# A change to a kernel

A Trainium2 kernel in Tile. Each change is traced through the code before it is run; then its result is given, and at the end why.

## The inputs

From the reference program:

~~~python
kernel_name = 'mk_cond_seq_d1_seqx_r2_a9e13e'
_drawn_inputs = setup_inputs
def setup_inputs(seed: int=0):
    np.random.seed(seed)
    _w = jnp.asarray
    def _rec_inputs():
        import jax
        import jax.numpy as jnp
        _rk = jax.random.key(seed)
        x = 7.22e-05 + 1 * jax.random.normal(jax.random.fold_in(_rk, 1), (2, 2048, 512), jnp.float32)
        _lenS = 2048 - jax.random.randint(jax.random.fold_in(_rk, 7), (2,), 0, max(1, 2048 // 4) + 1, jnp.int32)
        _lenS2 = 2048 - jax.random.randint(jax.random.fold_in(_rk, 8), (2,), 0, max(1, 2048 // 4) + 1, jnp.int32)
        cond_1024 = 0.0061147 + 1.02565 * jax.random.normal(jax.random.fold_in(_rk, 11), (2, 512), jnp.float32)
        return (x, cond_1024)
    x, cond_1024 = _rec_inputs()
    def _L0_cond_setup():
        import jax, jax.numpy as jnp
        import numpy as np
        DIM = 512
        FF_MULT = 2
        EPS = 1e-06
        def _ln(x):
            mu = jnp.mean(x, axis=-1, keepdims=True)
            var = jnp.mean(jnp.square(x - mu), axis=-1, keepdims=True)
            return (x - mu) * jax.lax.rsqrt(var + EPS)
        key = jax.random.key(seed)
        ks = jax.random.split(key, 12)
        b, n, d = (4, 1024, DIM)
        h = FF_MULT * d
        s = lambda fan_in: 1.0 / np.sqrt(fan_in)
        return {'x': jax.random.normal(ks[0], (b, n, d), jnp.float32), 't': jax.random.normal(ks[1], (b, d), jnp.float32), 'ada_w': jax.random.normal(ks[2], (d, 6 * d), jnp.float32) * s(d), 'ada_b': jnp.zeros((6 * d,), jnp.float32), 'ssm_w1': jax.random.normal(ks[3], (d, d), jnp.float32) * s(d), 'ssm_b1': jnp.zeros((d,), jnp.float32), 'ssm_w2': jax.random.normal(ks[4], (d, d), jnp.float32) * s(d), 'ssm_b2': jnp.zeros((d,), jnp.float32), 'ff_w1': jax.random.normal(ks[5], (d, h), jnp.float32) * s(d), 'ff_b1': jnp.zeros((h,), jnp.float32), 'ff_w2': jax.random.normal(ks[6], (h, d), jnp.float32) * s(h), 'ff_b2': jnp.zeros((d,), jnp.float32)}
    _L0_cond_all = _L0_cond_setup()
    _L0_cond_in = {k: v for k, v in _L0_cond_all.items() if k in ('ada_w', 'ada_b', 'ssm_w1', 'ssm_b1', 'ssm_w2', 'ssm_b2', 'ff_w1', 'ff_b1', 'ff_w2', 'ff_b2')}
    del _L0_cond_all
    return {'x': x, 'cond_1024': cond_1024, 'L0_cond_ada_w': _L0_cond_in['ada_w'], 'L0_cond_ada_b': _L0_cond_in['ada_b'], 'L0_cond_ssm_w1': _L0_cond_in['ssm_w1'], 'L0_cond_ssm_b1': _L0_cond_in['ssm_b1'], 'L0_cond_ssm_w2': _L0_cond_in['ssm_w2'], 'L0_cond_ssm_b2': _L0_cond_in['ssm_b2'], 'L0_cond_ff_w1': _L0_cond_in['ff_w1'], 'L0_cond_ff_b1': _L0_cond_in['ff_b1'], 'L0_cond_ff_w2': _L0_cond_in['ff_w2'], 'L0_cond_ff_b2': _L0_cond_in['ff_b2']}
def setup_inputs(seed=0):
    import zlib
    import numpy as np
    out = dict(_drawn_inputs(seed))
    spreads = {'L0_cond_ada_b': (0.0, 0.1),
     'L0_cond_ssm_b1': (0.0, 0.1),
     'L0_cond_ssm_b2': (0.0, 0.1),
     'L0_cond_ff_b1': (0.0, 0.1),
     'L0_cond_ff_b2': (0.0, 0.1)}
    factors = {}
    for name, (base, spread) in spreads.items():
        noise = np.random.default_rng([zlib.crc32(name.encode()), seed]).standard_normal(out[name].shape)
        drawn = base * np.exp(spread * noise) if base else spread * noise
        out[name] = jnp.asarray(drawn.astype(out[name].dtype))
    for name, factor in factors.items():
        out[name] = (out[name] * factor).astype(out[name].dtype)
    return out
~~~

## The kernel

This version passes the check below.

~~~python
from contextlib import ExitStack
import concourse.bass as bass
import concourse.tile as tile
from concourse import mybir
from concourse._compat import with_exitstack
from concourse.masks import make_identity
F32 = mybir.dt.float32
AF = mybir.ActivationFunctionType
ALU = mybir.AluOpType
EPS = 1e-06
@with_exitstack
def kernel_body(
    ctx: ExitStack,
    tc: tile.TileContext,
    x: bass.AP,
    cond: bass.AP,
    ada_w: bass.AP,
    ada_b: bass.AP,
    w1: bass.AP,
    b1: bass.AP,
    w2: bass.AP,
    b2: bass.AP,
    fw1: bass.AP,
    fb1: bass.AP,
    fw2: bass.AP,
    fb2: bass.AP,
    out: bass.AP,
):
    nc = tc.nc
    P = 128
    B, N, D = x.shape
    H = fw1.shape[1]
    KD = D // P
    KH = H // P
    C = 4
    TB = C * P
    NBLK = B * N // TB
    PER_B = N // TB
    NADA = ada_w.shape[1] // D
    const = ctx.enter_context(tc.tile_pool(name="const", bufs=1))
    adap = ctx.enter_context(tc.tile_pool(name="ada", bufs=4))
    xp = ctx.enter_context(tc.tile_pool(name="x", bufs=4))
    work = ctx.enter_context(tc.tile_pool(name="work", bufs=1))
    small = ctx.enter_context(tc.tile_pool(name="small", bufs=3))
    ps_t = ctx.enter_context(tc.tile_pool(name="ps_t", bufs=2, space=bass.MemoryType.PSUM))
    ps_h = ctx.enter_context(tc.tile_pool(name="ps_h", bufs=3, space=bass.MemoryType.PSUM))
    ps_o = ctx.enter_context(tc.tile_pool(name="ps_o", bufs=3, space=bass.MemoryType.PSUM))
    x_blk = x.flatten_outer_dims().rearrange("(i p c) d -> i p c d", p=P, c=C)
    out_blk = out.flatten_outer_dims().rearrange("(i p c) d -> i p c d", p=P, c=C)
    R_COND, R_ADA = 0, B * KD
    R_B1 = R_ADA + NADA * KD
    R_FB1 = R_B1 + KD
    ROWS = R_FB1 + KH
    rows = const.tile([ROWS, P], F32, tag="rows", name="rows")
    nc.sync.dma_start(out=rows[R_COND:R_ADA, :], in_=cond.rearrange("b (k p) -> (b k) p", p=P))
    nc.sync.dma_start(out=rows[R_ADA:R_B1, :], in_=ada_b.rearrange("(k p) -> k p", p=P))
    nc.sync.dma_start(out=rows[R_B1:R_FB1, :], in_=b1.rearrange("(k p) -> k p", p=P))
    nc.sync.dma_start(out=rows[R_FB1:ROWS, :], in_=fb1.rearrange("(k p) -> k p", p=P))
    xs = {}
    def load_x(i):
        xs[i] = xp.tile([P, C, D], F32, tag="x", name=f"x_{i}")
        nc.sync.dma_start(out=xs[i], in_=x_blk[i])
    ada = {}
    def load_ada(g):
        ada[g] = adap.tile([P, KD, D], F32, tag="ada", name=f"ada_{g}")
        nc.sync.dma_start(
            out=ada[g], in_=ada_w[:, g * D : (g + 1) * D].rearrange("(k p) n -> p k n", p=P)
        )
    def load_w(name, w):
        t = const.tile([P, w.shape[0] // P, w.shape[1]], F32, tag=name, name=name)
        nc.sync.dma_start(out=t, in_=w.rearrange("(k p) n -> p k n", p=P))
        return t
    def load_row(name, row):
        t = const.tile([P, D], F32, tag=name, name=name)
        nc.sync.dma_start(out=t, in_=row.unsqueeze(0).to_broadcast([P, D]))
        return t
    load_x(0)
    load_ada(0)
    load_ada(1)
    w1_sb = load_w("w1", w1)
    load_ada(2)
    gb_bc = {2: load_row("gb_msa", ada_b[2 * D : 3 * D])}
    w2_sb = load_w("w2", w2)
    b2_bc = load_row("b2_bc", b2)
    load_x(1)
    load_ada(3)
    fw1_sb = load_w("fw1", fw1)
    load_ada(4)
    load_ada(5)
    gb_bc[5] = load_row("gb_mlp", ada_b[5 * D : 6 * D])
    fw2_sb = load_w("fw2", fw2)
    fb2_bc = load_row("fb2_bc", fb2)
    load_x(2)
    ident = const.tile([P, P], F32, tag="ident", name="ident")
    make_identity(nc, ident)
    colsT = const.tile([P, ROWS], F32, tag="colsT", name="colsT")
    pt = ps_t.tile([P, 512], F32, tag="t", name="rowsT")
    nc.tensor.transpose(pt[:, :ROWS], rows, ident[:ROWS, :ROWS])
    nc.vector.tensor_copy(colsT, pt[:, :ROWS])
    b1T = colsT[:, R_B1:R_FB1]
    fb1T = colsT[:, R_FB1:ROWS]
    siluT = const.tile([P, KD, B], F32, tag="siluT", name="siluT")
    nc.scalar.activation(
        siluT.rearrange("p k b -> p b k"),
        colsT[:, R_COND:R_ADA].rearrange("p (b k) -> p b k", b=B),
        AF.Silu,
    )
    silu_bc = const.tile([P, KD * B, P], F32, tag="silu_bc", name="silu_bc")
    nc.vector.tensor_copy(
        silu_bc,
        siluT.rearrange("p k b -> p (k b)").unsqueeze(2).to_broadcast([P, KD * B, P]),
    )
    def modulation(g0):
        m = const.tile([P, 2 * KD, B], F32, tag=f"mod_{g0}", name=f"mod_{g0}")
        pm = ps_t.tile([P, 512], F32, tag="t", name=f"pmod_{g0}")
        pv = pm[:, : 2 * KD * B].rearrange("p (j b) -> p j b", b=B)
        for j in range(2 * KD):
            g, n = g0 + j // KD, j % KD
            for k in range(KD):
                nc.tensor.matmul(
                    pv[:, j, :],
                    ada[g][:, k, n * P : (n + 1) * P],
                    siluT[:, k, :],
                    start=(k == 0),
                    stop=(k == KD - 1),
                )
        bias = colsT[:, R_ADA + g0 * KD : R_ADA + (g0 + 2) * KD]
        nc.vector.tensor_tensor(
            m, pv, bias.unsqueeze(2).to_broadcast([P, 2 * KD, B]), ALU.add
        )
        nc.vector.tensor_scalar(m[:, KD:, :], m[:, KD:, :], 1.0, None, ALU.add)
        return m
    def gates(g):
        found = []
        for b in range(B):
            pg = ps_o.tile([P, D], F32, tag="o", name=f"pgate_{g}_{b}")
            for k in range(KD):
                nc.tensor.matmul(
                    pg, silu_bc[:, k * B + b, :], ada[g][:, k, :], start=(k == 0), stop=(k == KD - 1)
                )
            t = const.tile([P, D], F32, tag=f"gate_{g}_{b}", name=f"gate_{g}_{b}")
            nc.vector.tensor_tensor(t, pg, gb_bc[g], ALU.add)
            found.append(t)
        return found
    def norm(i, which):
        xt = xs[i]
        st = small.tile([P, C, nc.vector.BN_STATS_DIM], F32, tag="st", name=f"st{which}_{i}")
        mv = small.tile([P, C, nc.vector.BN_AGGR_DIM], F32, tag="mv", name=f"mv{which}_{i}")
        for c in range(C):
            nc.vector.bn_stats(st[:, c, :], xt[:, c, :])
            nc.vector.bn_aggr(mv[:, c, :], st[:, c, :])
        ve = small.tile([P, C], F32, tag="ve", name=f"ve{which}_{i}")
        nc.vector.tensor_scalar(ve, mv[:, :, 1], EPS, None, ALU.add)
        sd = small.tile([P, C], F32, tag="sd", name=f"sd{which}_{i}")
        nc.scalar.activation(sd, ve, AF.Sqrt)
        r = small.tile([P, C], F32, tag="r", name=f"r{which}_{i}")
        nc.vector.reciprocal(r, sd)
        e = small.tile([P, C], F32, tag="e", name=f"e{which}_{i}")
        nc.vector.tensor_tensor(e, r, r, ALU.mult)
        nc.vector.tensor_tensor(e, e, ve, ALU.mult)
        nc.vector.tensor_scalar(e, e, -0.5, 1.5, ALU.mult, ALU.add)
        rstd = small.tile([P, C], F32, tag="rstd", name=f"rstd{which}_{i}")
        nc.vector.tensor_tensor(rstd, r, e, ALU.mult)
        xn = work.tile([P, C, D], F32, tag="xn", name=f"xn{which}_{i}", bufs=2)
        for c in range(C):
            nc.vector.tensor_scalar(
                xn[:, c, :], xt[:, c, :], mv[:, c, 0:1], rstd[:, c : c + 1], ALU.subtract, ALU.mult
            )
        return xn
    def modulated(i, which, xn, mod):
        b = i // PER_B
        nT = work.tile([P, KD, TB], F32, tag=f"nT{which}", name=f"nT{which}_{i}")
        for k in range(KD):
            pt = ps_t.tile([P, TB], F32, tag="t", name=f"pt{which}_{i}_{k}")
            for c in range(C):
                nc.tensor.transpose(
                    pt[:, c * P : (c + 1) * P], xn[:, c, k * P : (k + 1) * P], ident
                )
            shift, scale = mod[:, k, b : b + 1], mod[:, KD + k, b : b + 1]
            if k % 2 == 0:
                nc.vector.tensor_scalar(nT[:, k, :], pt, scale, shift, ALU.mult, ALU.add)
            else:
                nc.scalar.activation(nT[:, k, :], pt, AF.Identity, bias=shift, scale=scale)
        return nT
    def hidden(i, which, nT, w, bT, func):
        K = w.shape[2] // P
        hT = work.tile([P, K, TB], F32, tag=f"hT{which}", name=f"hT{which}_{i}")
        for m in range(K):
            ph = ps_h.tile([P, TB], F32, tag="h", name=f"ph{which}_{i}_{m}")
            for k in range(KD):
                nc.tensor.matmul(
                    ph, w[:, k, m * P : (m + 1) * P], nT[:, k, :], start=(k == 0), stop=(k == KD - 1)
                )
            nc.scalar.activation(hT[:, m, :], ph, func, bias=bT[:, m : m + 1])
        return hT
    def residual(i, which, hT, w, b_bc, gate, slots, add):
        K = w.shape[1]
        for c in slots:
            po = ps_o.tile([P, D], F32, tag="o", name=f"po{which}_{i}_{c}")
            for k in range(K):
                nc.tensor.matmul(
                    po, hT[:, k, c * P : (c + 1) * P], w[:, k, :], start=(k == 0), stop=(k == K - 1)
                )
            t = work.tile([P, D], F32, tag="res", name=f"res{which}_{i}_{c}", bufs=3)
            nc.vector.tensor_tensor(t, po, b_bc, ALU.add)
            nc.gpsimd.tensor_tensor(t, t, gate[i // PER_B], ALU.mult)
            add.tensor_tensor(xs[i][:, c, :], xs[i][:, c, :], t, ALU.add)
    def store(i, half):
        s = slice(half * C // 2, (half + 1) * C // 2)
        nc.sync.dma_start(out=out_blk[i][:, s, :], in_=xs[i][:, s, :])
    mod_msa = modulation(0)
    n1 = modulated(0, 1, norm(0, 1), mod_msa)
    n2 = mod_mlp = gate_msa = gate_mlp = None
    for i in range(-1, NBLK):
        nxt, h1 = i + 1 < NBLK, None
        if i >= 0 and i + 3 < NBLK:
            load_x(i + 3)
        if nxt:
            h1 = hidden(i + 1, 1, n1, w1_sb, b1T, AF.Gelu)
        if gate_msa is None:
            gate_msa = gates(2)
        if i >= 0:
            h2 = hidden(i, 2, n2, fw1_sb, fb1T, AF.Gelu_apprx_tanh)
        if nxt:
            residual(i + 1, 1, h1, w2_sb, b2_bc, gate_msa, range(C), nc.vector)
            xn2 = norm(i + 1, 2)
        if i + 2 < NBLK:
            xn1 = norm(i + 2, 1)
        if mod_mlp is None:
            mod_mlp = modulation(3)
            gate_mlp = gates(5)
        if i >= 0:
            residual(i, 2, h2, fw2_sb, fb2_bc, gate_mlp, range(C // 2), nc.gpsimd)
            store(i, 0)
        if i + 2 < NBLK:
            n1 = modulated(i + 2, 1, xn1, mod_msa)
        if i >= 0:
            residual(i, 2, h2, fw2_sb, fb2_bc, gate_mlp, range(C // 2, C), nc.gpsimd)
            store(i, 1)
        if nxt:
            n2 = modulated(i + 1, 2, xn2, mod_mlp)
_INS = [
    "x",
    "cond_1024",
    "L0_cond_ada_w",
    "L0_cond_ada_b",
    "L0_cond_ssm_w1",
    "L0_cond_ssm_b1",
    "L0_cond_ssm_w2",
    "L0_cond_ssm_b2",
    "L0_cond_ff_w1",
    "L0_cond_ff_b1",
    "L0_cond_ff_w2",
    "L0_cond_ff_b2",
]
_OUTS = [((2, 2048, 512), "float32")]
def kernel(**inputs):
    import numpy as _np
    import concourse.bacc as _bacc
    import concourse.tile as _tile
    from concourse import mybir as _mybir
    from concourse.bass_utils import run_bass_kernel_spmd as _run
    nc = _bacc.Bacc("TRN2", target_bir_lowering=False, num_devices=1)
    arrays, args = {}, []
    for name in _INS:
        a = _np.ascontiguousarray(inputs[name])
        arrays[f"in_{name}_dram"] = a
        args.append(
            nc.dram_tensor(
                f"in_{name}_dram", a.shape, _mybir.dt.from_np(a.dtype), kind="ExternalInput"
            ).ap()
        )
    for i, (shape, dtype) in enumerate(_OUTS):
        dt = _mybir.dt.from_np(_np.dtype(dtype))
        args.append(nc.dram_tensor(f"out_{i}_dram", shape, dt, kind="ExternalOutput").ap())
    with _tile.TileContext(nc) as tc:
        kernel_body(tc, *args)
    r = _run(nc, [arrays], core_ids=[0])
    got = tuple(r.results[0][f"out_{i}_dram"] for i in range(len(_OUTS)))
    return got[0]
~~~

## The check

Each version is built for the chip and then run in the instruction-level simulator with its race detector on. The run must end, and the outputs must be finite and agree with the reference within bounds. A version can fail by a data race, a semaphore race, a deadlock, NaN or inf, wrong values, a read of memory that it has not written, or a refusal by the build. The simulator fills memory that was never written with NaN and refuses most reads of bytes that still belong to an earlier tile. Tile gives a tile its slot at its first write; tiles of one tag take their slots in the order in which the code first writes them, while other ready work may be reordered; a deadlock over slots is found when the kernel is built.

## Change 1, to the kernel above

~~~diff
--- before.py
+++ after.py
@@ -34,17 +34,18 @@
     KH = H // P
     C = 4
     TB = C * P
+    HT = TB // 2
     NBLK = B * N // TB
     PER_B = N // TB
     NADA = ada_w.shape[1] // D
     const = ctx.enter_context(tc.tile_pool(name="const", bufs=1))
-    adap = ctx.enter_context(tc.tile_pool(name="ada", bufs=4))
-    xp = ctx.enter_context(tc.tile_pool(name="x", bufs=4))
+    big = ctx.enter_context(tc.tile_pool(name="big", bufs=8))
+    sums = ctx.enter_context(tc.tile_pool(name="sums", bufs=5))
     work = ctx.enter_context(tc.tile_pool(name="work", bufs=1))
     small = ctx.enter_context(tc.tile_pool(name="small", bufs=3))
     ps_t = ctx.enter_context(tc.tile_pool(name="ps_t", bufs=2, space=bass.MemoryType.PSUM))
-    ps_h = ctx.enter_context(tc.tile_pool(name="ps_h", bufs=3, space=bass.MemoryType.PSUM))
-    ps_o = ctx.enter_context(tc.tile_pool(name="ps_o", bufs=3, space=bass.MemoryType.PSUM))
+    ps_g = ctx.enter_context(tc.tile_pool(name="ps_g", bufs=2, space=bass.MemoryType.PSUM))
+    ctx.enter_context(tc.manual_schedule(engines={mybir.EngineType.PE}))
     x_blk = x.flatten_outer_dims().rearrange("(i p c) d -> i p c d", p=P, c=C)
     out_blk = out.flatten_outer_dims().rearrange("(i p c) d -> i p c d", p=P, c=C)
     R_COND, R_ADA = 0, B * KD
@@ -56,22 +57,24 @@
     nc.sync.dma_start(out=rows[R_ADA:R_B1, :], in_=ada_b.rearrange("(k p) -> k p", p=P))
     nc.sync.dma_start(out=rows[R_B1:R_FB1, :], in_=b1.rearrange("(k p) -> k p", p=P))
     nc.sync.dma_start(out=rows[R_FB1:ROWS, :], in_=fb1.rearrange("(k p) -> k p", p=P))
+    def big_tile(name):
+        return big.tile([P, KD, D], F32, tag="big", name=name)
     xs = {}
     def load_x(i):
-        xs[i] = xp.tile([P, C, D], F32, tag="x", name=f"x_{i}")
+        xs[i] = big_tile(f"x_{i}")
         nc.sync.dma_start(out=xs[i], in_=x_blk[i])
     ada = {}
     def load_ada(g):
-        ada[g] = adap.tile([P, KD, D], F32, tag="ada", name=f"ada_{g}")
+        ada[g] = big_tile(f"ada_{g}")
         nc.sync.dma_start(
             out=ada[g], in_=ada_w[:, g * D : (g + 1) * D].rearrange("(k p) n -> p k n", p=P)
         )
-    def load_w(name, w):
-        t = const.tile([P, w.shape[0] // P, w.shape[1]], F32, tag=name, name=name)
+    def load_w(name, w, t=None):
+        if t is None:
+            t = const.tile([P, w.shape[0] // P, w.shape[1]], F32, tag=name, name=name)
         nc.sync.dma_start(out=t, in_=w.rearrange("(k p) n -> p k n", p=P))
         return t
-    def load_row(name, row):
-        t = const.tile([P, D], F32, tag=name, name=name)
+    def load_row(t, row):
         nc.sync.dma_start(out=t, in_=row.unsqueeze(0).to_broadcast([P, D]))
         return t
     load_x(0)
@@ -79,18 +82,17 @@
     load_ada(1)
     w1_sb = load_w("w1", w1)
     load_ada(2)
-    gb_bc = {2: load_row("gb_msa", ada_b[2 * D : 3 * D])}
+    brows = big_tile("brows")
+    gb_bc = {2: load_row(brows[:, 0, :], ada_b[2 * D : 3 * D])}
     w2_sb = load_w("w2", w2)
-    b2_bc = load_row("b2_bc", b2)
+    b2_bc = load_row(brows[:, 1, :], b2)
     load_x(1)
     load_ada(3)
     fw1_sb = load_w("fw1", fw1)
     load_ada(4)
-    load_ada(5)
-    gb_bc[5] = load_row("gb_mlp", ada_b[5 * D : 6 * D])
+    gb_bc[5] = load_row(brows[:, 2, :], ada_b[5 * D : 6 * D])
     fw2_sb = load_w("fw2", fw2)
-    fb2_bc = load_row("fb2_bc", fb2)
-    load_x(2)
+    fb2_bc = load_row(brows[:, 3, :], fb2)
     ident = const.tile([P, P], F32, tag="ident", name="ident")
     make_identity(nc, ident)
     colsT = const.tile([P, ROWS], F32, tag="colsT", name="colsT")
@@ -105,7 +107,7 @@
         colsT[:, R_COND:R_ADA].rearrange("p (b k) -> p b k", b=B),
         AF.Silu,
     )
-    silu_bc = const.tile([P, KD * B, P], F32, tag="silu_bc", name="silu_bc")
+    silu_bc = sums.tile([P, KD * B, P], F32, tag="s", name="silu_bc")
     nc.vector.tensor_copy(
         silu_bc,
         siluT.rearrange("p k b -> p (k b)").unsqueeze(2).to_broadcast([P, KD * B, P]),
@@ -133,15 +135,81 @@
     def gates(g):
         found = []
         for b in range(B):
-            pg = ps_o.tile([P, D], F32, tag="o", name=f"pgate_{g}_{b}")
+            pg = ps_g.tile([P, D], F32, tag="x", name=f"pgate_{g}_{b}")
             for k in range(KD):
                 nc.tensor.matmul(
                     pg, silu_bc[:, k * B + b, :], ada[g][:, k, :], start=(k == 0), stop=(k == KD - 1)
                 )
-            t = const.tile([P, D], F32, tag=f"gate_{g}_{b}", name=f"gate_{g}_{b}")
+            t = work.tile([P, D], F32, tag="gate", name=f"gate_{g}_{b}", bufs=3)
             nc.vector.tensor_tensor(t, pg, gb_bc[g], ALU.add)
             found.append(t)
         return found
+    def quarters(lo, hi, a, b):
+        return {"11": lo[:, :, a], "12": hi[:, :, a], "21": lo[:, :, b], "22": hi[:, :, b]}
+    def sums_of_first(q, s, eng, eng2=None):
+        eng2 = eng2 or eng
+        eng.tensor_tensor(s[1], q["11"], q["21"], ALU.subtract)
+        eng.tensor_tensor(q["21"], q["21"], q["22"], ALU.add)
+        eng2.tensor_tensor(s[0], q["21"], q["11"], ALU.subtract)
+        eng2.tensor_tensor(s[2], q["12"], s[0], ALU.subtract)
+    def sums_of_second(q, s, eng, eng2=None):
+        eng2 = eng2 or eng
+        eng.tensor_tensor(s[1], q["22"], q["12"], ALU.subtract)
+        eng.tensor_tensor(q["12"], q["12"], q["11"], ALU.subtract)
+        eng2.tensor_tensor(s[0], q["22"], q["12"], ALU.subtract)
+        eng2.tensor_tensor(s[2], q["21"], s[0], ALU.subtract)
+    def first_operands(q, s):
+        return {"P1": q["11"], "P2": q["12"], "P3": s[2], "P4": q["22"], "P5": q["21"], "P6": s[0], "P7": s[1]}
+    def second_operands(q, s):
+        return {"P1": q["11"], "P2": q["21"], "P3": q["22"], "P4": s[2], "P5": q["12"], "P6": s[0], "P7": s[1]}
+    def weight_of_first(name, w_sb):
+        K, M = w_sb.shape[1], w_sb.shape[2]
+        s = const.tile([P, 3, K // 2, M // 2], F32, tag=f"{name}_s", name=f"{name}_s")
+        lo, hi = w_sb[:, : K // 2, :], w_sb[:, K // 2 :, :]
+        q = quarters(lo, hi, slice(0, M // 2), slice(M // 2, M))
+        s = [s[:, j] for j in range(3)]
+        sums_of_first(q, s, nc.vector)
+        return first_operands(q, s)
+    w2_s, fw2_s = [
+        const.tile([P, 3, w.shape[0] // P // 2, D // 2], F32, tag=f"{n}_s", name=f"{n}_s")
+        for n, w in (("w2", w2), ("fw2", fw2))
+    ]
+    def weight_of_second(w_sb, s, gate, eng):
+        K = w_sb.shape[1]
+        for k in range(K):
+            eng.tensor_tensor(w_sb[:, k, :], w_sb[:, k, :], gate, ALU.mult)
+        lo, hi = w_sb[:, : K // 2, :], w_sb[:, K // 2 :, :]
+        q = {
+            "11": lo[:, :, : D // 2],
+            "12": lo[:, :, D // 2 :],
+            "21": hi[:, :, : D // 2],
+            "22": hi[:, :, D // 2 :],
+        }
+        s = [s[:, j] for j in range(3)]
+        sums_of_second(q, s, eng)
+        return second_operands(q, s)
+    ORDER = ("P1", "P2", "P6", "P5", "P7", "P3", "P4")
+    BANK = {"P1": "y", "P6": "y", "P7": "y", "P4": "y", "P2": "x", "P5": "v", "P3": "v"}
+    def group(name, kdim, lhs, rhs, after):
+        ps = {}
+        for p in ORDER:
+            b = BANK[p]
+            fresh = b not in ps
+            if fresh:
+                ps[b] = ps_g.tile([P, 2, HT], F32, tag=b, name=f"p{b}_{name}")
+            for j in range(2):
+                for k in range(kdim):
+                    nc.tensor.matmul(
+                        ps[b][:, j, :],
+                        lhs(p, j, k),
+                        rhs(p, j, k),
+                        start=(fresh and j == 0 and k == 0),
+                        stop=(p in ("P2", "P3", "P4") and k == kdim - 1),
+                        skip_group_check=True,
+                    )
+            after(p, ps)
+    def tmp(name):
+        return work.tile([P, 2, HT], F32, tag="tmp", name=name, bufs=4)
     def norm(i, which):
         xt = xs[i]
         st = small.tile([P, C, nc.vector.BN_STATS_DIM], F32, tag="st", name=f"st{which}_{i}")
@@ -161,81 +229,184 @@
         nc.vector.tensor_scalar(e, e, -0.5, 1.5, ALU.mult, ALU.add)
         rstd = small.tile([P, C], F32, tag="rstd", name=f"rstd{which}_{i}")
         nc.vector.tensor_tensor(rstd, r, e, ALU.mult)
-        xn = work.tile([P, C, D], F32, tag="xn", name=f"xn{which}_{i}", bufs=2)
+        return mv, rstd
+    def modulated(i, which, stats, mod):
+        b = i // PER_B
+        mv, rstd = stats
+        xn = []
         for c in range(C):
+            t = work.tile([P, D], F32, tag="xn", name=f"xn{which}_{i}_{c}", bufs=4)
             nc.vector.tensor_scalar(
-                xn[:, c, :], xt[:, c, :], mv[:, c, 0:1], rstd[:, c : c + 1], ALU.subtract, ALU.mult
+                t, xs[i][:, c, :], mv[:, c, 0:1], rstd[:, c : c + 1], ALU.subtract, ALU.mult
             )
-        return xn
-    def modulated(i, which, xn, mod):
-        b = i // PER_B
-        nT = work.tile([P, KD, TB], F32, tag=f"nT{which}", name=f"nT{which}_{i}")
+            xn.append(t)
+        nT = big_tile(f"nT{which}_{i}")
         for k in range(KD):
             pt = ps_t.tile([P, TB], F32, tag="t", name=f"pt{which}_{i}_{k}")
             for c in range(C):
                 nc.tensor.transpose(
-                    pt[:, c * P : (c + 1) * P], xn[:, c, k * P : (k + 1) * P], ident
+                    pt[:, c * P : (c + 1) * P], xn[c][:, k * P : (k + 1) * P], ident
                 )
             shift, scale = mod[:, k, b : b + 1], mod[:, KD + k, b : b + 1]
             if k % 2 == 0:
                 nc.vector.tensor_scalar(nT[:, k, :], pt, scale, shift, ALU.mult, ALU.add)
             else:
                 nc.scalar.activation(nT[:, k, :], pt, AF.Identity, bias=shift, scale=scale)
-        return nT
-    def hidden(i, which, nT, w, bT, func):
-        K = w.shape[2] // P
-        hT = work.tile([P, K, TB], F32, tag=f"hT{which}", name=f"hT{which}_{i}")
-        for m in range(K):
-            ph = ps_h.tile([P, TB], F32, tag="h", name=f"ph{which}_{i}_{m}")
-            for k in range(KD):
-                nc.tensor.matmul(
-                    ph, w[:, k, m * P : (m + 1) * P], nT[:, k, :], start=(k == 0), stop=(k == KD - 1)
-                )
-            nc.scalar.activation(hT[:, m, :], ph, func, bias=bT[:, m : m + 1])
-        return hT
-    def residual(i, which, hT, w, b_bc, gate, slots, add):
-        K = w.shape[1]
-        for c in slots:
-            po = ps_o.tile([P, D], F32, tag="o", name=f"po{which}_{i}_{c}")
-            for k in range(K):
-                nc.tensor.matmul(
-                    po, hT[:, k, c * P : (c + 1) * P], w[:, k, :], start=(k == 0), stop=(k == K - 1)
-                )
-            t = work.tile([P, D], F32, tag="res", name=f"res{which}_{i}_{c}", bufs=3)
-            nc.vector.tensor_tensor(t, po, b_bc, ALU.add)
-            nc.gpsimd.tensor_tensor(t, t, gate[i // PER_B], ALU.mult)
-            add.tensor_tensor(xs[i][:, c, :], xs[i][:, c, :], t, ALU.add)
+        s = sums.tile([P, 3, KD // 2, HT], F32, tag="s", name=f"nS{which}_{i}")
+        s = [s[:, j] for j in range(3)]
+        lo, hi = nT[:, : KD // 2, :], nT[:, KD // 2 :, :]
+        q = {"11": lo[:, :, :HT], "12": lo[:, :, HT:], "21": hi[:, :, :HT], "22": hi[:, :, HT:]}
+        sums_of_second(q, s, nc.gpsimd)
+        return second_operands(q, s)
+    def hidden(i, which, rhs, wops, bT, func, lo, hi, g):
+        m0 = 2 * g
+        half = bT.shape[1] // 2
+        tmps = {}
+        name = f"h{which}_{i}_{g}"
+        def bias(r):
+            cols = bT[:, r * half + m0 : r * half + m0 + 2]
+            return cols.unsqueeze(2).to_broadcast([P, 2, HT])
+        def act(dst, r, src, col):
+            nc.scalar.activation(dst[:, m0 : m0 + 2, col * HT : (col + 1) * HT], src, func)
+        def after(p, ps):
+            if p == "P1":
+                tmps["s1"] = tmp(f"s1{name}")
+                nc.vector.tensor_tensor(tmps["s1"], ps["y"], bias(0), ALU.add)
+            elif p == "P2":
+                nc.vector.tensor_tensor(tmps["s1"], ps["x"], tmps["s1"], ALU.add)
+                act(lo, 0, tmps["s1"], 0)
+            elif p == "P6":
+                tmps["u2"] = tmp(f"u2{name}")
+                nc.vector.tensor_tensor(tmps["u2"], ps["y"], bias(0), ALU.add)
+            elif p == "P5":
+                tmps["s5"] = tmp(f"s5{name}")
+                nc.vector.tensor_tensor(tmps["s5"], ps["v"], bias(1), ALU.add)
+            elif p == "P7":
+                nc.vector.tensor_tensor(tmps["s5"], ps["y"], tmps["s5"], ALU.add)
+                act(hi, 1, tmps["s5"], 1)
+            elif p == "P3":
+                nc.vector.tensor_tensor(tmps["u2"], ps["v"], tmps["u2"], ALU.add)
+                act(lo, 0, tmps["u2"], 1)
+            else:
+                for j in range(2):
+                    nc.scalar.activation(
+                        hi[:, m0 + j, :HT], ps["y"][:, j, :], func, bias=bT[:, half + m0 + j : half + m0 + j + 1]
+                    )
+        group(
+            name,
+            KD // 2,
+            lambda p, j, k: wops[p][:, k, (m0 + j) * P : (m0 + j + 1) * P],
+            lambda p, j, k: rhs[p][:, k, :],
+            after,
+        )
+    def add_bias(i, gb):
+        for c in range(C):
+            nc.gpsimd.tensor_tensor(xs[i][:, c, :], xs[i][:, c, :], gb, ALU.add)
+    def residual(i, which, hops, wops, kdim):
+        xt = xs[i]
+        F = D // 2
+        q = {
+            "11": xt[:, 0:2, :F],
+            "12": xt[:, 0:2, F:],
+            "21": xt[:, 2:4, :F],
+            "22": xt[:, 2:4, F:],
+        }
+        name = f"o{which}_{i}"
+        add = lambda o, a, b: nc.vector.tensor_tensor(o, a, b, ALU.add)
+        def after(p, ps):
+            if p == "P1":
+                add(q["11"], ps["y"], q["11"])
+            elif p == "P2":
+                add(q["11"], ps["x"], q["11"])
+            elif p == "P6":
+                add(q["12"], ps["y"], q["12"])
+            elif p == "P5":
+                add(q["22"], ps["v"], q["22"])
+            elif p == "P7":
+                add(q["22"], ps["y"], q["22"])
+            elif p == "P3":
+                add(q["12"], ps["v"], q["12"])
+            else:
+                add(q["21"], ps["y"], q["21"])
+        group(
+            name,
+            kdim,
+            lambda p, j, k: hops(p, j, k),
+            lambda p, j, k: wops[p][:, k, :],
+            after,
+        )
     def store(i, half):
         s = slice(half * C // 2, (half + 1) * C // 2)
         nc.sync.dma_start(out=out_blk[i][:, s, :], in_=xs[i][:, s, :])
+    def first_ops(i):
+        hA = big_tile(f"hA_{i}")
+        lo, hi = hA[:, : KD // 2, :], hA[:, KD // 2 :, :]
+        hidden(i, 1, n1, w1_ops, b1T, AF.Gelu, lo, hi, 0)
+        s = sums.tile([P, 3, KD // 2, HT], F32, tag="s", name=f"hSA_{i}")
+        s = [s[:, j] for j in range(3)]
+        q = quarters(lo, hi, slice(0, HT), slice(HT, TB))
+        sums_of_first(q, s, nc.gpsimd)
+        ops = first_operands(q, s)
+        return lambda p, j, k: ops[p][:, k, j * P : (j + 1) * P]
+    def second_ops(i):
+        lo, hi = big_tile(f"hClo_{i}"), big_tile(f"hChi_{i}")
+        parts = []
+        for g in range(KH // 4):
+            hidden(i, 2, n2, fw1_ops, fb1T, AF.Gelu_apprx_tanh, lo, hi, g)
+            s = sums.tile([P, 3, 2, HT], F32, tag="s", name=f"hSC_{i}_{g}")
+            s = [s[:, j] for j in range(3)]
+            q = quarters(lo[:, 2 * g : 2 * g + 2, :], hi[:, 2 * g : 2 * g + 2, :], slice(0, HT), slice(HT, TB))
+            sums_of_first(q, s, nc.gpsimd)
+            parts.append(first_operands(q, s))
+        return lambda p, j, k: parts[k // 2][p][:, k % 2, j * P : (j + 1) * P]
+    def gate_bias(gate, row, name):
+        t = work.tile([P, D], F32, tag="gb", name=name, bufs=2)
+        if row.space == bass.MemoryType.DRAM:
+            row = load_row(t, row)
+        nc.gpsimd.tensor_tensor(t, gate, row, ALU.mult)
+        return t
+    w1_ops = weight_of_first("w1", w1_sb)
     mod_msa = modulation(0)
     n1 = modulated(0, 1, norm(0, 1), mod_msa)
     n2 = mod_mlp = gate_msa = gate_mlp = None
+    w2_ops = fw2_ops = fw1_ops = gb2 = gfb2 = None
     for i in range(-1, NBLK):
-        nxt, h1 = i + 1 < NBLK, None
-        if i >= 0 and i + 3 < NBLK:
-            load_x(i + 3)
+        nxt, h1, h2 = i + 1 < NBLK, None, None
         if nxt:
-            h1 = hidden(i + 1, 1, n1, w1_sb, b1T, AF.Gelu)
+            h1 = first_ops(i + 1)
+        if i >= 0:
+            h2 = second_ops(i)
         if gate_msa is None:
             gate_msa = gates(2)
-        if i >= 0:
-            h2 = hidden(i, 2, n2, fw1_sb, fb1T, AF.Gelu_apprx_tanh)
+            load_ada(5)
         if nxt:
-            residual(i + 1, 1, h1, w2_sb, b2_bc, gate_msa, range(C), nc.vector)
+            b = (i + 1) // PER_B
+            if (i + 1) % PER_B == 0:
+                if b:
+                    load_w("w2", w2, w2_sb)
+                w2_ops = weight_of_second(w2_sb, w2_s, gate_msa[b], nc.gpsimd)
+                gb2 = gate_bias(gate_msa[b], b2 if b else b2_bc, f"gb2_{b}")
+            add_bias(i + 1, gb2)
+            residual(i + 1, 1, h1, w2_ops, KD // 2)
             xn2 = norm(i + 1, 2)
         if i + 2 < NBLK:
-            xn1 = norm(i + 2, 1)
+            if i >= 0:
+                load_x(i + 2)
+            n1 = modulated(i + 2, 1, norm(i + 2, 1), mod_msa)
         if mod_mlp is None:
+            fw1_ops = weight_of_first("fw1", fw1_sb)
             mod_mlp = modulation(3)
             gate_mlp = gates(5)
         if i >= 0:
-            residual(i, 2, h2, fw2_sb, fb2_bc, gate_mlp, range(C // 2), nc.gpsimd)
+            b = i // PER_B
+            if i % PER_B == 0:
+                if b:
+                    load_w("fw2", fw2, fw2_sb)
+                fw2_ops = weight_of_second(fw2_sb, fw2_s, gate_mlp[b], nc.gpsimd)
+                gfb2 = gate_bias(gate_mlp[b], fb2 if b else fb2_bc, f"gfb2_{b}")
+            add_bias(i, gfb2)
+            residual(i, 2, h2, fw2_ops, KH // 2)
             store(i, 0)
-        if i + 2 < NBLK:
-            n1 = modulated(i + 2, 1, xn1, mod_msa)
-        if i >= 0:
-            residual(i, 2, h2, fw2_sb, fb2_bc, gate_mlp, range(C // 2, C), nc.gpsimd)
             store(i, 1)
         if nxt:
             n2 = modulated(i + 1, 2, xn2, mod_mlp)
~~~

### Trace

**Step 1. Hunks in order.**
- Pools: `ada` and `x` merge into `big` (8 slots, tag "big"). `sums` has 5 slots. `ps_h` and `ps_o` become `ps_g` (2 slots for each of tags x, y, v). PE gets `manual_schedule`.
- Loads: x, ada and a new `brows` use `big`. `load_ada(5)` and `load_x(2)` move into the loop. `load_w` and `load_row` may take a target.
- `silu_bc` moves to `sums`; gates move to `work` tag "gate", 3 slots.
- New: quarter sums and operands, `weight_of_first`, `weight_of_second`, `group`, `tmp`.
- `norm` returns statistics; `modulated` normalises into four "xn" tiles, writes `nT` in `big` and its sums.
- `hidden` and `residual` use seven products; `add_bias` and `gate_bias` are new.
- Loop: new order, weights rebuilt for batch 1 at i=3 (`w2`) and i=4 (`fw2`).

**Step 2. Does it fit?** SBUF bytes per partition:
- const: w1 8192, w2 8192, fw1 16384, fw2 16384, sums 6144+6144+12288+12288, and about 1376 for rows, ident, colsT, siluT and mods: 87392.
- big: 8 × 8192 = 65536. sums: 5 × 6144 = 30720.
- work: gate 6144, xn 8192, tmp 8192, gb 4096 = 26624.
- small: 3 × 288 = 864.

The total is 211136. The Trainium skill's SBUF page gives about 208 KiB usable, leaving about 1.7 KiB. PSUM: 2 for `ps_t` plus 6 for `ps_g` is exactly 8 banks, and `[P, 2, HT]` fp32 is 2048 bytes, one bank.

**Step 3. Can the `big` slots deadlock, with PE held to code order?** First writes fill 8: x0, ada0, ada1, ada2, brows, x1, ada3, ada4.
- `modulation(0)` frees ada0 and ada1; nT1_0 and hA_0 take them (8 live). After `hidden`, nT1_0 frees; `gates(2)` frees ada2; ada5 takes one. Residual 0 frees hA_0; nT1_1 enters. `modulation(3)` and `gates(5)` free ada3, ada4, ada5; nT2_0 enters. Live: x0, x1, brows, nT1_1, nT2_0.
- i=0: hA_1, hClo_0, hChi_0 make 8 even with nothing freed. nT1_1, nT2_0 and hA_1 free before x_2 and nT1_2 need slots. `gfb2` ends brows.
- Middle trip i=3: x3, x4, nT1_4, nT2_3, hA_4, hClo, hChi is 7, so x5 can take the eighth slot, then nT1_5 reuses a slot of nT1_4, nT2_3 or hA_4.
- i=7: only x7, nT2_7, hClo, hChi.

No write needs a slot whose last reader stands later in PE order.

**Step 4. Other rings.** sums: silu_bc, nS1_0, hSA_0, nS1_1 peak below 5, and silu_bc ends at `gates(5)`. At i=0, nS1_1, nS2_0, hSA_1, hSC_0_0, hSC_0_1 are five at most, and nS1_2 follows freed ones. Gate: four tiles in three slots; gate_5_1 needs gate_2_0, whose last reads, `weight_of_second(w2_sb, ...)` and `gate_bias`, come earlier in i=-1. gb: gb2_1 at i=3 needs gb2_0, last read by `add_bias(3)` at i=2; gfb2_1 at i=4 needs gfb2_0, last read at i=3. tmp: three per group, all consumed inside it. Statistics: mv2 lives across one mv1, with three slots.

**Step 5. Is the algebra right?** First operand: s1 = A11−A21, q21 becomes A21+A22, s0 = that − A11, s2 = A12 − s0. Second: s1 = B22−B12, q12 becomes B12−B11, s0 = B22−q12, s2 = B21−s0, the negated usual term, so P4 is added. Products: P5 = (A21+A22)(B12−B11), P6 = s0·s0, P7 = s1·s1, P3 = s2·B22, P4 = A22·s2. Required: C11 = P1+P2, C12 = P1+P6+P5+P3, C21 = P1+P6+P7+P4, C22 = P1+P6+P7+P5.

Bank y holds P1, then P1+P6, then +P7, then +P4; v holds P5, then P5+P3. In `hidden`, s1 reads y after P1 and adds x; u2 reads y after P6 and later adds v; s5 reads v after P5 and adds y after P7; the last reads y. All four match. `residual` adds the same terms into x in place, and each quarter gets its complete sum.

**Step 6. Are quarters oriented correctly?** lhsT is k by m, so A12 is the second k half at the first m half: `"12": hi[:, :, a]` agrees. B12 is first k half, second columns: `lo[:, :, HT:]` agrees. hidden rows: w1 half is 2 chunks, one group; fw1 half is 4, g = 0 and 1, m0 = 0 and 2, reaching column 512 of a 512 half. In `residual`, j selects chunk 0 or 1 of a 256-token half, matching `xt[:, 0:2, :F]`. For FF, k = 0..3 maps to `parts[k // 2]`, index k % 2, with fw2's `lo` four chunks. Bias columns `r * half + m0` agree.

**Step 7. Written bits.** `start=(fresh and j == 0 and k == 0)`: is j=1's first matmul safe? The skill's PSUM page says the first flag clears bits over the whole bank, so j=1 overwrites at k=0 and adds at k=1. P6 starts with bits set and adds, as wanted. The reads of y and v between products are synchronised reads of a partial sum, which that page allows; Tile orders the next matmul after each read in the same tile. No second group shares the bank while it is live.

**Step 8. In-place weights and residual.** `w1_ops` is built once; q21 is overwritten and thereafter used only as P5. For batch 1 `load_w("w2", w2, w2_sb)` restores raw w2 before gating, after residual(3,1); fw2 reloads at i=4 after residual(3,2). The folded form is x + gate·b + h·(w·gate), equal to the old one. `gate_bias` at b=1 loads t from DRAM, then multiplies in place, so the released brows is not read.

`modulated(i + 1, 2, xn2, mod_mlp)` now reads x late: x_{i+1} was last changed by residual(i+1,1), and `add_bias(i+1, gfb2)` comes only next trip. Likewise x_{i+2} is unmodified at its first normalisation.

**Step 9. Operand legality and names.** GpSimd touches only SBUF tiles. Each VectorE add has at most one PSUM input. Every compute operand starts at partition 0. `fw1_ops` is set at i=-1 before second_ops(0); `fw2_ops` at i=0. Whether `row.space`, `skip_group_check` and `manual_schedule` behave as their names suggest is not shown by the printed lines.

**Step 10. Weighing.** No fault has been found. The riskiest new access is the partial-sum sharing of bank y, closed by the single `start` on the fresh bank and by the reads in `after`. The remaining risks are the narrow SBUF margin and builder options out of sight. The forecast is a pass.

Verdict before the run: it passes the check (chance of passing: 87 in 100).

### Result

The version passed the check.

## Why change 1 passed

A near version deadlocked:

~~~text
DeadlockException: Deadlock detected!
Tile xn1_0_3_196 (needed by I-197, InstTensorScalarPtr from kernel.py::236) is waiting for a slot of tag 'xn' of pool 'work' (bufs=3); all of that tag's slots are held by xn1_0_0_190, xn1_0_1_192, xn1_0_2_194.
If the tiles on a line above must be live at the same time, raise bufs= for their tag or give some of them another tag.
  line 446, in kernel: with _tile.TileContext(nc) as tc:
~~~

From that version to this one:

~~~diff
--- before.py
+++ after.py
@@ -91,5 +91,4 @@
     fw1_sb = load_w("fw1", fw1)
     load_ada(4)
-    load_ada(5)
     gb_bc[5] = load_row(brows[:, 2, :], ada_b[5 * D : 6 * D])
     fw2_sb = load_w("fw2", fw2)
@@ -211,5 +210,5 @@
             after(p, ps)
     def tmp(name):
-        return work.tile([P, 2, HT], F32, tag="tmp", name=name, bufs=5)
+        return work.tile([P, 2, HT], F32, tag="tmp", name=name, bufs=4)
     def norm(i, which):
         xt = xs[i]
@@ -231,14 +230,15 @@
         rstd = small.tile([P, C], F32, tag="rstd", name=f"rstd{which}_{i}")
         nc.vector.tensor_tensor(rstd, r, e, ALU.mult)
+        return mv, rstd
+    def modulated(i, which, stats, mod):
+        b = i // PER_B
+        mv, rstd = stats
         xn = []
         for c in range(C):
-            t = work.tile([P, D], F32, tag="xn", name=f"xn{which}_{i}_{c}", bufs=3)
+            t = work.tile([P, D], F32, tag="xn", name=f"xn{which}_{i}_{c}", bufs=4)
             nc.vector.tensor_scalar(
-                t, xt[:, c, :], mv[:, c, 0:1], rstd[:, c : c + 1], ALU.subtract, ALU.mult
+                t, xs[i][:, c, :], mv[:, c, 0:1], rstd[:, c : c + 1], ALU.subtract, ALU.mult
             )
             xn.append(t)
-        return xn
-    def modulated(i, which, xn, mod):
-        b = i // PER_B
         nT = big_tile(f"nT{which}_{i}")
         for k in range(KD):
@@ -379,4 +379,5 @@
         if gate_msa is None:
             gate_msa = gates(2)
+            load_ada(5)
         if nxt:
             b = (i + 1) // PER_B
~~~

The easiest place to break is the `xn` ring. The original kernel held one `[P, C, D]` tile per normalisation, with two slots; change 1 splits it into four tiles, one per `c`. In `modulated`, the loop over `k` is outermost and each trip transposes `xn[c]` for all four `c`. So `xn[0]` is read until k=3, while k=0 already needs `xn[3]`: four tiles must be live together. `bufs=4` with tag "xn" supplies exactly that.

The near version had `bufs=3`, and its message shows it: `xn1_0_3_196` waits while the first three tiles hold all slots. The rule comes from the message and this loop order.

Moving the normalisation into `modulated` matters too (not run alone). Otherwise `xn2`'s four tiles would hold all slots while `xn1`, which is transposed first, waited.

Placing `load_ada(5)` after `gates(2)` takes pressure off the `big` ring (not run alone). Issued earlier, x_0, ada_2, brows, x_1, ada_3, ada_4, ada_5 and nT1_0 would fill the eight `big` slots. `hA_0` would wait for nT1_0, which the matmuls of `hidden` release without it: VectorE moves the sums up to P3 into `tmp` tiles and within `hidden` only the activations write `hA_0`, so these lines show no cycle there.

The `tmp` cut from 5 to 4 saves 2048 bytes: with five the total would be 213184, above about 212,800 (not run).

On a chip. No chip run of this version is shown, and a pass in the simulator leaves that open.

The trace in hindsight. Steps 3 and 4 carried the pass by walking the `big`, `sums`, gate and gb rings, and Steps 5 to 7 by matching the seven products to bank y, v and x. The recount of Step 2 agrees: 211136 bytes, about 1,700 below about 212,800.

The gap is the `xn` ring. Step 4, "Other rings", leaves it out, and Step 2 only adds up its 8192 bytes, so the place where the near version deadlocked was not tested.

Step 9 left `row.space`, `skip_group_check` and `manual_schedule` open; the result shows that the builder accepts them in this use and that the run agrees in the simulator. Steps 3 and 4 rested on PE keeping code order, which the name `manual_schedule` suggests but no printed line states.

To carry over. When one tile is split into several tiles of a shared tag, count how many the consuming loop needs live before the first one's last read, and compare that with `bufs`. Check also that a second set is not first written before the earlier set is consumed, unless `bufs` covers the tiles of both that are live together.
